# A change to a kernel

A Trainium2 kernel in raw Bass. Each change is traced through the code before it is run; then its result is given, and at the end why.

## The inputs

From the reference program:

~~~python
kernel_name = 'mk_perceiver_d1_seqx_r4_1cd5a0'
~~~

The reference program's inputs, by name, type and shape:

~~~text
x: float32 [4, 64, 256]
ctx_512: float32 [4, 1024, 128]
L0_xattn_Wq: float32 [256, 1024]
L0_xattn_Wk: float32 [128, 1024]
L0_xattn_Wv: float32 [128, 1024]
L0_xattn_Wo: float32 [1024, 256]
L0_xattn_bo: float32 [256]
L0_attn_k: float32 [2048, 256]
L0_attn_v: float32 [2048, 256]
L0_ffn_router_w: float32 [8, 256]
L0_ffn_w1: float32 [8, 256, 1024]
L0_ffn_b1: float32 [8, 1024]
L0_ffn_w2: float32 [8, 1024, 256]
L0_ffn_b2: float32 [8, 256]
~~~

## The kernel

This version passes the check below. Parts that the changes do not touch are left out, as marked.

~~~python
from contextlib import ExitStack
from math import log
import itertools
import concourse.bass as bass
from concourse import mybir
F32 = mybir.dt.float32
I32 = mybir.dt.int32
F16 = mybir.dt.float16
ALU = mybir.AluOpType
ACT = mybir.ActivationFunctionType
AX = mybir.AxisListType
P = 128
# ... lines 13 to 15 left out
WSCALE = 256.0
BELOW_ONE = 1.0 - 2.0 ** -24
VSCALE = 256.0
GSCALE = 2.0 ** 14
# ... lines 20 to 24 left out
def perceiver_kernel(nc, x, ctx_in, wq, wk, wv, wo, bo, bank_k, bank_v, router_w, w1, b1, w2, b2, out):
    B, SEQ, D = x.shape
    KEYS, CD = ctx_in.shape[1:]
# ... lines 28 to 31 left out
    E, _, HID = w1.shape
    CAP = int(SEQ * 2.0 / E) + 1
    TOK = B * SEQ
    NJ = TOK // P
    DC = D // P
    KC = KEYS // P
    MC = INNER // P
    NB = NBANK // P
    HC = HID // P
    TPB = H * SEQ // P
    TILES = B * TPB
    GT = 4
    GROUPS = TILES // GT
# ... lines 45 to 50 stand in the diff
        def sem(name):
            return stack.enter_context(nc.semaphore(name))
        x_sb = sb("x_sb", [P, NJ, D])
        xn = sb("xn", [P, NJ, D])
        x1 = sb("x1", [P, NJ, D])
        xT = sb("xT", [P, DC, TOK])
        bo_bc = sb("bo_bc", [P, D])
        region_a = sb("region_a", [P, 4096])
        wk_sb = sb("wk_sb", [P, INNER])
        region_w = sb("region_w", [P, MC * CD])
        ctx_in32 = sb("ctx_in32", [P, 2, KC, CD])
        wv_sb = sb("wv_sb", [P, INNER])
        wo_sb = sb("wo_sb", [P, MC, D])
        region_q = sb("region_q", [P, 4096])
        region_c = sb("region_c", [P, 4096])
        region_x = sb("region_x", [P, 2 * KEYS])
        region_p = sb("region_p", [P, 3 * KEYS])
        region_t = sb("region_t", [P, 8192])
        region_0 = sb("region_0", [P, 4096])
        region_1 = sb("region_1", [P, 4096])
        region_k = sb("region_k", [P, 4096])
        region_v = sb("region_v", [P, NB * D])
# ... lines 73 to 84 stand in the diff
        slot_no = sb("slot_no", [P, NJ, AS])
        count17 = sb("count17", [P, CAP], I32)
# ... lines 87 to 120 left out
        aT = region_w[:, :].rearrange("p (m t) -> p m t", m=MC)
        rb = [r.rearrange("p (m b s) -> p m b s", m=4, b=2)
# ... lines 123 to 137 stand in the diff
        actT = halves(region_t[:, 4096:8192]).rearrange("p w (j i t) -> p w j i t", j=NJ, i=NB)
        v_sb = region_k[:, :]
        v_split = halves(region_v[:, :])
# ... lines 141 to 163 stand in the diff
            return ps[:, r, n * BANK:n * BANK + width]
        def score_ps(g):
            return ps[:, 0, (g % 2) * KEYS:(g % 2 + 1) * KEYS]
        TURN0, TURN1, PV, MISC = range(4)
# ... lines 168 to 174 stand in the diff
        out_done = sem("out_done")
        pool_step = sem("pool_step")
# ... lines 177 to 181 left out
        turned = sem("turned")
# ... lines 183 to 187 left out
        small_ps, small_ok = sem("small_ps"), sem("small_ok")
        ctx_hi = sem("ctx_hi")
        ctx_lo = sem("ctx_lo")
# ... lines 191 to 205 left out
        scored = sem("scored")
# ... lines 207 to 217 left out
        vp_ps = sem("vp_ps")
        early_ps, early_out = sem("early_ps"), sem("early_out")
        vp_out = sem("vp_out")
        bank_ps = sem("bank_ps")
# ... lines 222 to 239 left out
        gather_ps = sem("gather_ps")
        gather_act = sem("gather_act")
# ... lines 242 to 258 stand in the diff
        SETUP = 2
        dma_tiles = {g for g in range(TILES - GT) if g % 3 or g == 0}
        pe_tiles = [g for g in range(TILES) if g not in dma_tiles]
        STEPS = TILES + 2
# ... lines 263 to 279 left out
        def first_unit(g):
            return SETUP + 2 * pe_tiles.index(g)
        EH = E // 2
# ... lines 283 to 291 left out
        def _(sp):
            def load_w1(e):
                n = e % RING
                if n == e:
                    if n == 0:
                        for key in staged_items[-STAGES:]:
                            sp.wait_ge(part_turned[slot(key)], turned_count(key))
# ... lines 299 to 307 stand in the diff
                    sp.wait_ge(w1_lo, DC * (n - 1))
# ... lines 309 to 315 stand in the diff
                load_w1(e)
                load_w2(e)
            sp.dma_start(x_sb[:, :, :], x.rearrange("(j b) s d -> (b s) j d", j=NJ)).then_inc(x_in, 16)
            wq_v = wq.rearrange("(c p) n -> p c n", p=P)
            sp.dma_start(wq_sb[:, :, 0:BANK], wq_v[:, :, 0:BANK]).then_inc(wq_in[0], 16)
            sp.dma_start(wk_sb[:, :], wk).then_inc(wk_in, 16)
# ... lines 322 to 328 stand in the diff
            sp.dma_start(v_sb.rearrange("p (i d) -> p i d", i=NB), bank_v.rearrange("(p i) d -> p i d", i=NB)).then_inc(v_in, 16)
            def context(b):
                sp.wait_ge(ctx_lo, b - 1)
                if b == 2:
                    sp.wait_ge(turned, 2)
                sp.dma_start(ctx_in32[:, b % 2], ctx_v[b]).then_inc(ctx_ld[b], 16)
            context(2)
            def turn_context(b):
                sp.wait_ge(ctx_lo, b + 1)
                if b >= 2:
                    sp.wait_ge(scored, TPB * (b - 1))
# ... lines 340 to 346 left out
            for g in range(TILES):
# ... lines 348 to 358 left out
                if g in k_load_at:
                    n = k_load_at[g]
                    sp.dma_start(k_sb[:, 4 * n:4 * n + 4], k_v[:, 4 * n:4 * n + 4]).then_inc(k_in[n], 16)
                if g == 13:
                    sp.dma_start(wv_sb[:, :], wv).then_inc(wv_in, 16)
                if g == 14:
# ... lines 365 to 380 stand in the diff
                sp.dma_start(out_v[j], fin[:, j]).then_inc(out_done, 16)
            sp.wait_ge(out_done, 16 * NJ)
        @block.gpsimd
        def _(pool):
            steps = 0
            def link(ins):
                nonlocal steps
                steps += 1
                ins.then_inc(pool_step, 1)
                pool.wait_ge(pool_step, steps)
# ... lines 391 to 396 left out
            pool.affine_select(out=ident[:, :], in_=ident[:, :], compare_op=ALU.not_equal, fill=1.0,
                               base=0, pattern=[[-1, P]], channel_multiplier=1).then_inc(consts, 1)
# ... lines 399 to 410 left out
            def rank_constants():
                link(pool.memset(same_batch[:, :], 0.0))
                link(pool.memset(tie_factor[:, :], 1.0))
                for n in range(P // SEQ):
                    rows = slice(n * SEQ, (n + 1) * SEQ)
                    link(pool.memset(same_batch[rows, rows], 1.0))
                    link(pool.tensor_copy(own_column[rows, :], ident[rows, rows]))
                    link(pool.affine_select(out=tie_factor[rows, :], in_=tie_factor[rows, :], compare_op=ALU.is_gt,
                                            fill=BELOW_ONE, base=1, pattern=[[1, SEQ]], channel_multiplier=-1))
                link(pool.iota(count17[:, :], pattern=[[1, CAP]], base=0, channel_multiplier=0))
                link(pool.memset(slot_no[:, :, :], -1.0))
                for j in range(NJ):
# ... lines 423 to 428 stand in the diff
                n = item_no[key]
                if n < POOL_HI:
                    pool.wait_ge(exped, key[1] + 1)
                    link(pool.tensor_copy(staged[:, slot(key), 0], src))
                else:
                    pool.wait_ge(part_hi, n - POOL_HI + 1)
                pool.tensor_tensor(staged[:, slot(key), 1], src, staged[:, slot(key), 0], ALU.subtract).then_inc(part_lo, 1)
            def value_op(n):
                piece, op = divmod(n, 3)
                cols = slice(4 * piece * D, 4 * (piece + 1) * D)
# ... lines 439 to 486 left out
            pool.tensor_tensor(lexp[:, 0, :], euler[:, 0:1].to_broadcast([P, E]), larg[:, :], ALU.pow).then_inc(lexp_pool, 1)
            pool.wait_ge(prob_ok, 1)
            for dst, row, done in ((spread_in[0], own_column, spread_pool), (own_bound[0], tie_factor, bound_pool)):
                for h in range(2):
                    es = slice(h * EH, (h + 1) * EH)
                    pool.tensor_tensor(dst[:, es], per_expert(prob[:, 0, es]), per_token(row[:, :]), ALU.mult).then_inc(done, 1)
            lo, hi = 1, 2
            pool.wait_ge(var_ok, 7)
            power()
            def tokens_lo(j):
# ... lines 497 to 512 stand in the diff
                if u >= 2:
                    pe.wait_ge(turn_dve, u - 1)
            def turn(u, blocks):
                free_unit(u)
                for dst, src, idn in blocks:
                    mm = pe.transpose(dst, src, idn)
                mm.then_inc(turned, 1)
# ... lines 520 to 618 left out
            def values(j, half):
# ... lines 620 to 623 left out
                if j == 0:
                    dst = bank(1, MISC)
# ... lines 626 to 629 left out
                else:
                    dst = bank(1, half)
# ... lines 632 to 649 left out
            def turn_x1(j):
                pe.wait_ge(normed, NJ + j + 1)
                dst = bank(1, MISC)
# ... lines 653 to 704 left out
            def gather(j):
                pe.wait_ge(own_ok, j + 1)
                pe.wait_ge(xn_lo, j + 1)
# ... lines 708 to 714 stand in the diff
                if e < 2:
# ... lines 716 to 723 left out
                if e >= 2:
                    pe.wait_ge(hid_in, 2 * (e - 1))
                for m in range(HC):
                    hid = bank(0, 2 * (e % 2) + m // 4)
                    for c in range(DC):
                        for ww, xw in PARTS:
                            mm = pe.matmul(hid[:, (m % 4) * AS + slots.start:(m % 4) * AS + slots.stop],
                                           w1_split[e % 3][:, ww, c, m * P:(m + 1) * P], xgT[:, xw, c, e, slots],
# ... lines 732 to 778 stand in the diff
                    scores(g)
# ... lines 780 to 790 stand in the diff
                    pe.wait_ge(small_ok, 1)
                    queries(4, bank(1, MISC))
# ... lines 793 to 849 left out
            expert_up(0, slice(0, SLOTS))
            expert_up(1, slice(0, SLOTS))
# ... lines 852 to 867 stand in the diff
            def copy_turned(u, dst):
                act.wait_ge(turned, u + 1)
                act.copy(dst, bank(1, u % 2)).then_inc(turn_act, 1)
            def context_hi(b):
                act.wait_ge(ctx_ld[b], 16)
                act.copy(ctx_sb[:, b, 0], ctx_in32[:, b % 2]).then_inc(ctx_hi, 1)
            def qk_hi_part(n):
                act.wait_ge(qk_ps, n + 1)
                act.mul(qt[:, 0, :, 2 * n:2 * n + 2, :], qk_banks[n].rearrange("p (b q s) -> p b q s", b=B, q=2),
                        HD ** -0.5 / WSCALE).then_inc(qk_hi, 1)
# ... lines 878 to 955 left out
            def load_table(function):
                at_ = next(loads)
# ... lines 958 to 978 left out
            def first_hi(e):
                act.wait_ge(w1_in[e % RING], 16 * (e // RING + 1))
# ... lines 981 to 984 left out
                elif e == 1:
                    act.wait_ge(vp_ps, 2)
                else:
                    act.wait_ge(scored, TILES)
                for c in range(DC):
                    if e < 2:
# ... lines 991 to 1001 stand in the diff
            for n in range(4):
# ... lines 1003 to 1010 stand in the diff
            bank_turned(1, (0,))
# ... lines 1012 to 1021 left out
            load_table(ACT.Gelu)
            gathered(1, [0])
            first_hi(2)
            for e in range(E):
                for half in range(2):
# ... lines 1027 to 1046 stand in the diff
            def link(ins):
                nonlocal steps
                steps += 1
                ins.then_inc(dve_step, 1)
                dve.wait_ge(dve_step, steps)
            def lo_part(dst, hi, src, scale=None):
                if scale:
                    return dve.scalar_tensor_tensor(out=dst, in0=src, scalar=scale, in1=hi, op0=ALU.mult,
                                                    op1=ALU.subtract)
                return dve.tensor_tensor(dst, src, hi, ALU.subtract)
# ... lines 1057 to 1082 left out
            def query_weights_lo(n):
                dve.wait_ge(wq_hi, n + 1)
                cols = slice(256 * n, 256 * (n + 1))
# ... lines 1086 to 1110 left out
            def scale_values(j, half):
                dve.wait_ge(vp_ps if j else early_ps, half + 1)
                dve.wait_ge(misc_act, 4 * j + 3 + half)
                dve.tensor_tensor(aT[:, 4 * half:4 * half + 4, :],
                                  (bank(1, half) if j else bank(1, MISC)).rearrange("p (m t) -> p m t", m=4),
                                  rb[half].rearrange("p m b s -> p m (b s)"), ALU.mult).then_inc(vp_out if j else early_out, 1)
            def x1_lo(j):
                dve.wait_ge(x1T_hi, j + 1)
                lo_part(xT_split[:, 1, :, j * P:(j + 1) * P], xT_split[:, 0, :, j * P:(j + 1) * P],
                        bank(1, MISC, D).rearrange("p (c t) -> p c t", c=DC)).then_inc(x1T_ok, 1)
            def first_lo(e, cs=range(DC)):
                for c in cs:
# ... lines 1123 to 1128 stand in the diff
                    dve.tensor_copy(xgT[:, 1, c, :, j * SLOTS:(j + 1) * SLOTS],
                                    bank(j, 2 * c + 1)[:, 0:E * SLOTS].rearrange("p (e s) -> p e s",
                                                                                 e=E)).then_inc(gather_dve, 1)
            def residual1(j):
                dve.wait_ge(wo_ps, j + 1)
                dve.wait_ge(resid, NJ)
                dve.tensor_tensor(x1[:, j, :], bank(1, MISC)[:, 0:D], x1[:, j, :], ALU.add).then_inc(x1_ok, 1)
# ... lines 1136 to 1168 left out
            def router_spread():
# ... lines 1170 to 1172 left out
                for h in range(2):
                    es = slice(h * EH, (h + 1) * EH)
                    dve.scalar_tensor_tensor(out=spread_in[1][:, es], in0=per_expert(lexp[:, 1, es]), scalar=lrec[:, 1:2],
                                             in1=per_token(own_column[:, :]), op0=ALU.mult, op1=ALU.mult).then_inc(spread_ok, 1)
                for h in range(2):
                    es = slice(h * EH, (h + 1) * EH)
# ... lines 1179 to 1182 left out
            def compare(j, h):
                nonlocal steps
                es = slice(h * EH, (h + 1) * EH)
# ... lines 1186 to 1188 left out
                dve.tensor_tensor(above[j][:, es], bank(j, 2 + h, EH * SEQ).rearrange("p (e t) -> p e t", e=EH),
                                  own_bound[j][:, es], ALU.is_gt).then_inc(dve_step, 1)
                steps += 1
                return steps
            def count(j, h, compared):
                nonlocal steps
                es = slice(h * EH, (h + 1) * EH)
                dve.wait_ge(dve_step, compared)
                dve.tensor_reduce(rank[:, j, es], above[j][:, es], AX.X, ALU.add).then_inc(dve_step, 1)
# ... lines 1198 to 1204 stand in the diff
                if g >= 10 and (g - 10) % GT == 0:
                    copy_attended((g - 10) // GT)
# ... lines 1207 to 1210 left out
                if g < TILES:
                    dve.wait_ge(scored, g + 1)
                    dve.tensor_reduce(nmax[:, g:g + 1], score_ps(g), AX.X, ALU.max, negate=True).then_inc(nmax_ok, 1)
                    dve.wait_ge(nmax_ok, g + 1)
                    dve.tensor_scalar(nbias[:, g:g + 1], nmax[:, g:g + 1], log(PSCALE), None, ALU.add).then_inc(maxed, 1)
# ... lines 1216 to 1222 stand in the diff
                    qk_lo_part(n + 1)
                if g in (1, 3):
                    query_copy((g + 3) // 2)
                if g in recip_at:
# ... lines 1227 to 1231 left out
                    dve.tensor_copy(rden_wide, rden[:, GT * k:GT * k + GT].rearrange("p (q a) -> p q a", a=1).to_broadcast([P, GT, HD])).then_inc(recip, 1)
                if g >= 2 and g - 2 not in dma_tiles:
# ... lines 1234 to 1236 left out
                    for half in range(2):
                        lo_turned(first_unit(q) + half, *(pT[:, q % TURNED, w, 4 * half:4 * half + 4, :] for w in (1, 0)))
                if g == 26:
                    ln2 = variance(x1, [0])
                if g == 27:
                    normalise(x1, [0], ln2)
# ... lines 1243 to 1248 stand in the diff
            scale_values(1, 0)
            scale_values(1, 1)
# ... lines 1251 to 1257 stand in the diff
            x2_turned(0)
            bank_turned(1, [0])
# ... lines 1260 to 1281 left out
            dve.scalar_tensor_tensor(out=prob16[:, :, :, 1], in0=prob[:, :, :], scalar=GSCALE, in1=prob16[:, :, :, 0],
                                     op0=ALU.mult, op1=ALU.subtract).then_inc(prob16_ok, 1)
            gathered(1)
            def add_b1(e):
                for half in range(2):
                    dve.wait_ge(hid_ps, 2 * e + half + 1)
                    if e >= 2:
                        dve.wait_ge(hid_ok, 2 * (e - 2) + half + 1)
                    at_ = e * HC + 4 * half
                    dve.scalar_tensor_tensor(
                        out=h_in[:, e % 2, 4 * half:4 * half + 4, :],
                        in0=bank(0, 2 * (e % 2) + half)[:, 0:4 * AS].rearrange("p (m s) -> p m s", m=4),
                        scalar=1.0 / WSCALE, op0=ALU.mult, op1=ALU.add,
# ... lines 1295 to 1317 stand in the diff
_INS = ['x', 'ctx_512', 'L0_xattn_Wq', 'L0_xattn_Wk', 'L0_xattn_Wv', 'L0_xattn_Wo', 'L0_xattn_bo', 'L0_attn_k',
        'L0_attn_v', 'L0_ffn_router_w', 'L0_ffn_w1', 'L0_ffn_b1', 'L0_ffn_w2', 'L0_ffn_b2']
# ... lines 1320 to 1338 left out
~~~

## The check

Each version is built for the chip and then run in the instruction-level simulator with its race detector on. The run must end, and the outputs must be finite and agree with the reference within bounds. A version can fail by a data race, a semaphore race, a deadlock, NaN or inf, wrong values, a read of memory that it has not written, or a refusal by the build. The simulator fills memory that was never written with NaN and refuses most reads of bytes that still belong to an earlier tile.

## Change 1, to the kernel above

~~~diff
--- before.py
+++ after.py
@@ -45,6 +45,11 @@
     SLOTS = 2 * CAP
     AS = NJ * SLOTS
     RING = 4
+    GE = 3
+    EGROUPS = [range(n, min(n + GE, E)) for n in range(0, E, GE)]
+    LAST = len(EGROUPS) - 1
+    ROWS = GE * SLOTS
+    SPLIT2 = 3
     with ExitStack() as stack:
         def sb(name, shape, dt=F32):
             return stack.enter_context(nc.sbuf_tensor(name, shape, dt))
@@ -73,12 +78,12 @@
         ident = sb("ident", [P, P])
         ident16 = sb("ident16", [P, P], F16)
         prob16 = sb("prob16", [P, NJ, E, 2], F16)
-        slot_raw = sb("slot_raw", [AS, E])
-        slot_prob = sb("slot_prob", [AS, E])
+        slot_pick = sb("slot_pick", [ROWS, GE, 2])
+        slot_prob = sb("slot_prob", [ROWS, NJ * len(EGROUPS)])
         rw_sb = sb("rw_sb", [E, D])
         rwT = sb("rwT", [P, DC, E])
-        b1_sb = sb("b1_sb", [E * HC, P])
-        b1T = sb("b1T", [P, E * HC])
+        b1_sb = sb("b1_sb", [E * HC + 2 * E, P])
+        b1T = sb("b1T", [P, E * HC + 2 * E])
         same_batch = sb("same_batch", [P, P])
         own_column = sb("own_column", [P, SEQ])
         tie_factor = sb("tie_factor", [P, SEQ])
@@ -123,15 +128,19 @@
               for r in (wk_sb[:, 0:BANK], xT[:, :, :].rearrange("p c t -> p (c t)"))]
         def halves(region, n=None):
             return region.bitcast(F16).rearrange("p (w n) -> p w n", w=2)
-        def result_ps(e):
-            return (bank(0, 0) if e == E - 1 else bank(1, 1))[0:AS, 0:D]
+        def outcome_ps(n, d):
+            es = len(EGROUPS[n])
+            dst = bank(0, 1) if n == LAST and d else bank(1, 1)[:, d * NJ * SLOTS * es:]
+            return dst[:, 0:NJ * SLOTS * es].rearrange("p (j e s) -> p j e s", j=NJ, s=SLOTS)
+        def rows_ps(n, j):
+            return (bank(0, 0) if n == LAST and j else bank(1, 0)[:, j * D:])[0:SLOTS * len(EGROUPS[n]), 0:D]
         qt = halves(region_q[:, :]).rearrange("p w (b h s) -> p w b h s", b=B, h=H)
         ctx_sb = region_c[:, :].bitcast(F16).rearrange("p (b w c d) -> p b w c d", b=B, w=2, c=KC)
         ctxT = region_x[:, :].bitcast(F16).rearrange("p (n w k) -> p n w k", n=2, w=2)
         w1_split = [halves(r).rearrange("p w (c h) -> p w c h", c=DC)
                     for r in (region_x[:, :], region_a[:, 2048:4096], region_v[:, 0:2048])]
         probs = region_p[:, :].rearrange("p (n k) -> p n k", n=3)
-        b2_bc = region_p[0:AS, 0:E * D].rearrange("p (e d) -> p e d", e=E)
+        b2T = b1T[:, E * HC:].rearrange("p (e d) -> p d e", d=2)
         pT = region_t[:, 0:TURNED * KEYS].bitcast(F16).rearrange("p (n w c q) -> p n w c q", n=TURNED, w=2, c=KC)
         staged = region_0[:, 0:STAGES * KEYS].bitcast(F16).rearrange("p (n w k) -> p n w k", n=STAGES, w=2)
         act_bank = [region_t[:, 2048 * (1 - j):2048 * (2 - j)] for j in range(NJ)]
@@ -141,23 +150,30 @@
         k_sb = region_1[:, :].rearrange("p (i d) -> p i d", i=NB)
         kT = region_1[:, :].bitcast(F16).rearrange("p (i w c n) -> p i w c n", i=4, w=2, c=DC)
         xT_split = halves(wk_sb[:, BANK:BANK + DC * TOK]).rearrange("p w (c t) -> p w c t", c=DC)
-        rings = [region_0, region_k, region_c, region_q]
+        rings = [region_0, region_k, region_q, region_c]
         w1_sb = [r[:, 0:2048].rearrange("p (c n) -> p c n", c=DC) for r in rings]
         w2_sb = [r[:, 2048:4096].rearrange("p (m d) -> p m d", m=HC) for r in rings]
+        w2_split = [halves(r).rearrange("p w (m d) -> p w m d", m=HC)
+                    for r in (ctx_in32[:, :, :, :].rearrange("p b c d -> p (b c d)"), region_p[:, 0:2048], region_a[:, 0:2048])]
         at = 0
         def carve(n):
             nonlocal at
             at += n
             return region_1[:, at - n:at]
-        own = carve(NJ * E * AS // 2).bitcast(F16).rearrange("p (j e s) -> p j e s", j=NJ, e=E)
+        own = carve(NJ * E * SLOTS // 2).bitcast(F16).rearrange("p (j e s) -> p j e s", j=NJ, e=E)
         xgT = halves(carve(DC * E * AS)).rearrange("p w (c e s) -> p w c e s", c=DC, e=E)
-        ownT = carve(TOK).bitcast(F16)[0:AS, :].rearrange("p (n t) -> p n t", n=2)
-        y_split = region_t[0:AS, 0:2 * D].bitcast(F16).rearrange("p (n w d) -> p n w d", n=2, w=2)
-        y_sb = region_t[0:AS, 2304:2304 + 2 * D].rearrange("p (n d) -> p n d", n=2)
-        ownT_last = region_t[0:AS, 2816:2816 + TOK]
+        ownT = carve(TOK).bitcast(F16)[0:ROWS, :].rearrange("p (n t) -> p n t", n=LAST)
+        ownT_last = carve(TOK)[0:SLOTS * len(EGROUPS[LAST]), :]
+        y_last = region_t[0:SLOTS * len(EGROUPS[LAST]), 2304:2304 + NJ * D].rearrange("p (j d) -> p j d", j=NJ)
+        y_split = region_t[0:ROWS, 2816:2816 + LAST * NJ * D].bitcast(F16).rearrange("p (n w j d) -> p n w j d", n=LAST, w=2, j=NJ)
+        y_cols = 2 * NJ * ROWS
+        yT = [region_t[:, 6656 + n * y_cols:6656 + n * y_cols + 2 * NJ * SLOTS * len(es)].rearrange(
+            "p (d j e s) -> p d j e s", d=2, j=NJ, s=SLOTS) for n, es in enumerate(EGROUPS)]
+        slot_all = region_t[0:ROWS, 7936:7936 + NJ * len(EGROUPS) * 2 * GE].rearrange("p (n e w) -> p n e w", e=GE, w=2)
         h_in = region_t[:, 1024:1024 + 2 * HC * AS].rearrange("p (n m s) -> p n m s", n=2, m=HC)
         h_act = region_t[:, 4096:4096 + 2 * HC * AS].rearrange("p (n m s) -> p n m s", n=2, m=HC)
-        fin = region_t[:, 6144:6144 + NJ * D].rearrange("p (j d) -> p j d", j=NJ)
+        h_split = halves(region_t[:, 5184:5184 + 2 * HC * AS]).rearrange("p w (n m s) -> p w n m s", n=2, m=HC)
+        fin = region_t[:, 0:NJ * D].rearrange("p (j d) -> p j d", j=NJ)
         xn_split = halves(region_t[:, 2 * D:2 * D + NJ * D]).rearrange("p w (j d) -> p w j d", j=NJ)
         ps = stack.enter_context(nc.psum_tensor("ps", [P, 2, 4 * BANK], F32))
         def bank(r, n, width=BANK):
@@ -168,7 +184,7 @@
         x_in, wk_in, wv_in, wo_in, bo_in = (sem(f"{n}_in") for n in ("x", "wk", "wv", "wo", "bo"))
         wq_in = [sem(f"wq_half{n}_in") for n in range(2)]
         ctx_ld = [sem(f"ctx{b}_in") for b in range(B)]
-        rw_in, b1_in, b2_in, v_in = (sem(f"{n}_in") for n in ("rw", "b1", "b2", "v"))
+        rw_in, b1_in, v_in = (sem(f"{n}_in") for n in ("rw", "b1", "v"))
         k_in = [sem(f"k_piece{n}_in") for n in range(4)]
         w1_in = [sem(f"w1_slot{n}_in") for n in range(RING)]
         w2_in = [sem(f"w2_slot{n}_in") for n in range(RING)]
@@ -242,17 +258,16 @@
         hid_ps = sem("hid_ps")
         hid_in = sem("hid_in")
         hid_ok = sem("hid_ok")
-        cleared = sem("cleared")
         prob16_ok = sem("prob16_ok")
         slot_ps, slot_read, slot_ok = sem("slot_ps"), sem("slot_read"), sem("slot_ok")
-        b2_scaled = sem("b2_scaled")
         ownT_ps = sem("ownT_ps")
         ownT_ok = sem("ownT_ok")
         y_hi, y_lo = sem("y_hi"), sem("y_lo")
         mixed_last = sem("mixed_last")
-        y_ps = sem("y_ps")
-        y_ok = sem("y_ok")
-        mixed = sem("mixed")
+        y_half, y_ps = sem("y_half"), sem("y_ps")
+        yT_ok, rows_turned = sem("yT_ok"), sem("rows_turned")
+        y_last_dve, y_last_act = sem("y_last_dve"), sem("y_last_act")
+        w2_hi, w2_lo, h_hi, h_lo = sem("w2_hi"), sem("w2_lo"), sem("h_hi"), sem("h_lo")
         fin_ok = sem("fin_ok")
         dve_step = sem("dve_step")
         act_step = sem("act_step")
@@ -299,9 +314,9 @@
                     if n == 1:
                         sp.wait_ge(v_lo, 4)
                     if n == 2:
+                        sp.wait_ge(scored, TILES)
+                    if n == 3:
                         sp.wait_ge(pv_ps, TILES)
-                    if n == 3:
-                        sp.wait_ge(scored, TILES)
                 elif n < 2:
                     sp.wait_ge(first_split, DC * (n + 1))
                 else:
@@ -309,7 +324,9 @@
                 sp.dma_start(w1_sb[n], w1[e].rearrange("(c p) n -> p c n", p=P)).then_inc(w1_in[n], 16)
             def load_w2(e):
                 n = e % RING
-                if e >= RING:
+                if RING <= e < RING + SPLIT2:
+                    sp.wait_ge(w2_lo, 2 * (e - RING + 1))
+                elif e >= RING:
                     sp.wait_ge(y_ps, e - RING + 1)
                 sp.dma_start(w2_sb[n], w2[e].rearrange("(m p) d -> p m d", p=P)).then_inc(w2_in[n], 16)
             def expert(e):
@@ -322,7 +339,8 @@
             ctx_v = ctx_in.rearrange("b (p c) d -> b p c d", c=KC)
             sp.dma_start(ctx_in32[:, 0], ctx_v[0]).then_inc(ctx_ld[0], 16)
             sp.dma_start(rw_sb[:, :], router_w).then_inc(rw_in, 16)
-            sp.dma_start(b1_sb[:, :], b1.rearrange("e (m p) -> (e m) p", p=P)).then_inc(b1_in, 16)
+            sp.dma_start(b1_sb[0:E * HC, :], b1.rearrange("e (m p) -> (e m) p", p=P)).then_inc(b1_in, 16)
+            sp.dma_start(b1_sb[E * HC:E * HC + 2 * E, :], b2.rearrange("e (m p) -> (e m) p", p=P)).then_inc(b1_in, 16)
             sp.dma_start(wq_sb[:, :, BANK:INNER], wq_v[:, :, BANK:INNER]).then_inc(wq_in[1], 16)
             sp.dma_start(bo_bc[:, :], bo.rearrange("(a d) -> a d", a=1).to_broadcast([P, D])).then_inc(bo_in, 16)
             sp.dma_start(ctx_in32[:, 1], ctx_v[1]).then_inc(ctx_ld[1], 16)
@@ -365,16 +383,16 @@
                     sp.dma_start(wo_sb[:, :, :], wo.rearrange("(m p) d -> p m d", p=P)).then_inc(wo_in, 16)
             expert(0)
             expert(1)
-            sp.wait_ge(turned, first_unit(TILES - 1) + 2)
-            sp.dma_start(b2_bc, b2.rearrange("(a e) d -> a e d", a=1).to_broadcast([AS, E, D])).then_inc(b2_in, 16)
+            expert(2)
             expert(3)
-            expert(2)
-            for e in range(RING, RING + 3):
-                load_w1(e)
-            load_w2(RING)
-            load_w1(RING + 3)
-            for e in range(RING + 1, E):
-                load_w2(e)
+            load_w1(4)
+            load_w2(4)
+            load_w1(5)
+            load_w2(5)
+            load_w2(6)
+            load_w1(6)
+            load_w1(7)
+            load_w2(7)
             out_v = out.rearrange("(j b) s d -> j (b s) d", j=NJ)
             for j in range(NJ):
                 sp.wait_ge(fin_ok, j + 1)
@@ -423,6 +441,12 @@
                     for n in range(2):
                         at_ = j * SLOTS + n * CAP
                         link(pool.tensor_copy(slot_no[64 * n:64 * n + 64, j, at_:at_ + CAP], count17[64 * n:64 * n + 64, :]))
+                link(pool.memset(slot_pick[:, :, :], 1.0 / GSCALE))
+                for w in range(2):
+                    link(pool.affine_select(out=slot_pick[:, :, w], in_=slot_pick[:, :, w], compare_op=ALU.is_gt, fill=0.0,
+                                            base=1, pattern=[[-SLOTS, GE]], channel_multiplier=1))
+                    link(pool.affine_select(out=slot_pick[:, :, w], in_=slot_pick[:, :, w], compare_op=ALU.is_gt, fill=0.0,
+                                            base=SLOTS, pattern=[[SLOTS, GE]], channel_multiplier=-1))
                 link(pool.tensor_copy(ident16[:, :], ident[:, :]))
                 pool.sem_inc(consts, 1)
             def staged_lo(key, src):
@@ -497,16 +521,15 @@
                 pool.wait_ge(xn_hi, j + 1)
                 pool.tensor_tensor(xn_split[:, 1, j, :], xn[:, j, :], xn_split[:, 0, j, :], ALU.subtract).then_inc(xn_lo, 1)
             tokens_lo(0)
-            pool.wait_ge(bank_ps, 4 * NJ)
-            for other in range(NJ):
-                pool.memset(own[:, 1 - other, :, other * SLOTS:(other + 1) * SLOTS], 0.0).then_inc(cleared, 1)
             tokens_lo(1)
-            for e in range(E - 1):
-                pool.wait_ge(y_hi, e + 1)
-                if e >= 2:
-                    pool.wait_ge(mixed, e - 1)
-                pool.tensor_tensor(y_split[:, e % 2, 1, :], y_sb[:, e % 2, :], y_split[:, e % 2, 0, :],
-                                   ALU.subtract).then_inc(y_lo, 1)
+            for e in range(SPLIT2):
+                for half in range(2):
+                    ms = slice(4 * half, 4 * half + 4)
+                    pool.wait_ge(hid_ok, 2 * e + half + 1)
+                    if e >= 2:
+                        pool.wait_ge(y_ps, e - 1)
+                    pool.tensor_tensor(h_split[:, 1, e % 2, ms, :], h_act[:, e % 2, ms, :], h_split[:, 0, e % 2, ms, :],
+                                       ALU.subtract).then_inc(h_lo, 1)
         @block.tensor
         def _(pe):
             def free_unit(u):
@@ -708,7 +731,7 @@
                 for c in range(DC):
                     for w in range(2):
                         mm = pe.matmul(bank(j, 2 * c + w)[:, 0:E * SLOTS], xn_split[:, w, j, c * P:(c + 1) * P],
-                                       own[:, j, :, j * SLOTS:(j + 1) * SLOTS],
+                                       own[:, j, :, :].rearrange("p e s -> p (e s)"),
                                        start=True, stop=True)
                         mm.then_inc(gather_ps, 1)
             def expert_up(e, slots):
@@ -732,47 +755,68 @@
                                            start=(c == 0 and ww + xw == 0), stop=(c == DC - 1 and ww == 1))
                     if m % 4 == 3 and slots.stop == AS:
                         mm.then_inc(hid_ps, 1)
+            def owned(n, j):
+                return own[:, j, EGROUPS[n].start:EGROUPS[n].stop, :].rearrange("p e s -> p (e s)")
             def slot_probs():
-                pe.wait_ge(cleared, NJ)
                 pe.wait_ge(prob16_ok, 1)
-                for e in range(E):
+                for n, es in enumerate(EGROUPS):
                     for j in range(NJ):
-                        at_ = 2 * (NJ * e + j)
-                        mm = pe.matmul(bank(0, 3)[0:AS, 480 + at_:480 + at_ + 2], own[:, j, e, :], prob16[:, j, e, :], start=True, stop=True)
+                        at_ = 480 + 2 * (NJ * es.start + j * len(es))
+                        mm = pe.matmul(bank(0, 3)[0:SLOTS * len(es), at_:at_ + 2 * len(es)], owned(n, j),
+                                       prob16[:, j, es.start:es.stop, :].rearrange("p e w -> p (e w)"), start=True, stop=True)
                 mm.then_inc(slot_ps, 1)
-            def turn_own(e):
-                if e:
-                    pe.wait_ge(ownT_ok, e)
+            def turn_own(n):
                 for j in range(NJ):
-                    mm = pe.matmul(bank(1, 0)[0:AS, j * P:(j + 1) * P], own[:, j, e, :], ident16[:, :], start=True, stop=True)
+                    dst = bank(1, 2) if n == LAST else bank(1, 0)[:, n * TOK:(n + 1) * TOK]
+                    mm = pe.matmul(dst[0:SLOTS * len(EGROUPS[n]), j * P:(j + 1) * P], owned(n, j), ident16[:, :],
+                                   start=True, stop=True)
                 mm.then_inc(ownT_ps, 1)
             def expert_down(e):
-                pe.wait_ge(w2_in[e % RING], 16 * (e // RING + 1))
-                pe.wait_ge(hid_ok, 2 * (e + 1))
-                if e == E - 1:
-                    pe.wait_ge(hid_in, 2 * (E - 1))
-                elif e:
-                    pe.wait_ge(y_ok, e)
-                for m in range(HC):
-                    mm = pe.matmul(result_ps(e), h_act[:, e % 2, m, :], w2_sb[e % RING][:, m, :],
-                                   start=(m == 0), stop=(m == HC - 1))
+                n, q = divmod(e, GE)
+                if e < SPLIT2:
+                    pe.wait_ge(w2_lo, 2 * (e + 1))
+                    pe.wait_ge(h_hi, 2 * (e + 1))
+                    parts = [(w2_split[e][:, ww], h_split[:, hw, e % 2]) for ww, hw in ((0, 0), (1, 0), (0, 1))]
+                else:
+                    pe.wait_ge(w2_in[e % RING], 16 * (e // RING + 1))
+                    pe.wait_ge(hid_ok, 2 * (e + 1))
+                    parts = [(w2_sb[e % RING], h_act[:, e % 2])]
+                if n and q == 0:
+                    pe.wait_ge(yT_ok, 2 * n)
+                for d in range(2):
+                    for k, (weight, hidden) in enumerate(parts):
+                        if k == 2:
+                            pe.wait_ge(h_lo, 2 * (e + 1))
+                        for m in range(HC):
+                            mm = pe.matmul(outcome_ps(n, d)[:, :, q, :], weight[:, m, d * P:(d + 1) * P],
+                                           hidden[:, m, :].rearrange("p (j s) -> p j s", j=NJ),
+                                           start=(m == 0 and k == 0), stop=(m == HC - 1 and k == len(parts) - 1))
+                    if e == E - 1 and d == 0:
+                        mm.then_inc(y_half, 1)
                 mm.then_inc(y_ps, 1)
-            def mix(e):
-                pe.wait_ge(ownT_ok, e + 1)
+            def turn_rows(n):
+                if n == 0:
+                    pe.wait_ge(ownT_ok, 1)
+                else:
+                    pe.wait_ge(y_lo, NJ * n)
+                for d in range(2):
+                    pe.wait_ge(yT_ok, 2 * n + d + 1)
+                    for j in range(NJ):
+                        mm = pe.transpose(rows_ps(n, j)[:, d * P:(d + 1) * P], yT[n][:, d, j].rearrange("p e s -> p (e s)"),
+                                          ident[:, :])
+                        if d:
+                            mm.then_inc(rows_turned, 1)
+            def mix(n):
+                pe.wait_ge(ownT_ok, 2)
                 for w in range(2):
-                    if w == 0:
-                        pe.wait_ge(y_hi, e + 1)
-                    else:
-                        pe.wait_ge(y_lo, e + 1)
                     for j in range(NJ):
-                        mm = pe.matmul(bank(1, 2 + j)[:, 0:D], ownT[:, e % 2, j * P:(j + 1) * P], y_split[:, e % 2, w, :],
-                                       start=(e == 0 and w == 0), stop=False)
-                mm.then_inc(mixed, 1)
+                        pe.wait_ge(y_lo if w else y_hi, NJ * n + j + 1)
+                        pe.matmul(bank(1, 2 + j)[:, 0:D], ownT[:, n, j * P:(j + 1) * P], y_split[:, n, w, j, :],
+                                  start=(n == 0 and w == 0), stop=False)
             def mix_last():
-                pe.wait_ge(ownT_ok, E)
-                pe.wait_ge(y_ok, E)
                 for j in range(NJ):
-                    pe.matmul(bank(1, 2 + j)[:, 0:D], ownT_last[:, j * P:(j + 1) * P], y_sb[:, (E - 1) % 2, :],
+                    pe.wait_ge(y_last_act if j else y_last_dve, 1)
+                    pe.matmul(bank(1, 2 + j)[:, 0:D], ownT_last[:, j * P:(j + 1) * P], y_last[:, j, :],
                               start=False, stop=True).then_inc(mixed_last, 1)
             for g in range(STEPS):
                 if g < TILES:
@@ -780,11 +824,11 @@
                 if g == 0:
                     pe.wait_ge(wkT_dve, 1)
                     pe.wait_ge(rw_ok, 1)
-                    pe.wait_ge(b1_in, 16)
+                    pe.wait_ge(b1_in, 32)
                     for c in range(DC):
                         pe.transpose(bank(1, MISC)[:, c * E:(c + 1) * E], rw_sb[:, c * P:(c + 1) * P], ident[0:E, 0:E])
-                    pe.transpose(bank(1, MISC)[:, 64:64 + E * HC], b1_sb[:, :],
-                                 ident[0:E * HC, 0:E * HC]).then_inc(small_ps, 1)
+                    pe.transpose(bank(1, MISC)[:, 64:64 + E * HC + 2 * E], b1_sb[:, :],
+                                 ident[0:E * HC + 2 * E, 0:E * HC + 2 * E]).then_inc(small_ps, 1)
                 if g == 1:
                     pe.wait_ge(q_act, 2)
                     query_keys(2, (bank(1, TURN0), bank(1, TURN1)))
@@ -852,16 +896,18 @@
             gather(1)
             slot_probs()
             expert_up(0, slice(SLOTS, AS))
-            turn_own(0)
-            pe.wait_ge(slot_read, 1)
+            for n in range(LAST + 1):
+                turn_own(n)
+            pe.wait_ge(slot_read, 2)
             for e in range(E):
                 if e + 1 < E:
                     expert_up(e + 1, slice(SLOTS if e == 0 else 0, AS))
-                if e + 1 < E:
-                    turn_own(e + 1)
+                if e and e % GE == 0:
+                    turn_rows(e // GE - 1)
                 expert_down(e)
-                if e:
-                    mix(e - 1)
+                if e and e % GE == 0:
+                    mix(e // GE - 1)
+            turn_rows(LAST)
             mix_last()
         @block.scalar
         def _(act):
@@ -991,11 +1037,23 @@
                         act.wait_ge(first_scaled, DC * e + c + 1)
                     act.mul(w1_split[e % 3][:, 0, c], w1_sb[e % RING][:, c], 1.0 if e < 2 else WSCALE).then_inc(w1_hi, 1)
             first_hi(0)
-            def result_hi(e):
-                act.wait_ge(y_ok, e + 1)
-                if e >= 2:
-                    act.wait_ge(mixed, e - 1)
-                act.copy(y_split[:, e % 2, 0, :], y_sb[:, e % 2, :]).then_inc(y_hi, 1)
+            def rows_hi(n):
+                act.wait_ge(slot_ok, 3)
+                act.wait_ge(rows_turned, NJ * (n + 1))
+                for j in range(NJ):
+                    act.mul(y_split[:, n, 0, j, :], rows_ps(n, j), slot_prob[:, NJ * n + j:NJ * n + j + 1]).then_inc(y_hi, 1)
+            def second_hi(e, pieces=range(2)):
+                act.wait_ge(w2_in[e], 16)
+                if e == 0:
+                    act.wait_ge(ctx_lo, B)
+                elif e == 1:
+                    act.wait_ge(turned, first_unit(TILES - 1) + 2)
+                else:
+                    act.wait_ge(vp_ps, 2)
+                for n in pieces:
+                    ms = slice(4 * n, 4 * n + 4)
+                    act.mul(w2_split[e][:, 0, ms, :], w2_sb[e][:, ms, :], WSCALE).then_inc(w2_hi, 1)
+            second_hi(0)
             bank_norm(0, range(4))
             load_table(ACT.Gelu)
             recip_copy(GROUPS - 1)
@@ -1003,8 +1061,11 @@
                 bank_gelu(0, n)
             bank_turned(0, (0, 1))
             bank_turned(0, (2, 3))
+            second_hi(1)
             first_hi(1)
+            second_hi(2, [0])
             x1_turned(1)
+            second_hi(2, [1])
             bank_norm(1, range(4))
             bank_gelu(1, 0)
             bank_gelu(1, 1)
@@ -1027,20 +1088,23 @@
                     act.wait_ge(hid_in, 2 * e + half + 1)
                     if e >= 2:
                         act.wait_ge(y_ps, e - 1)
+                    if e < SPLIT2:
+                        act.activation(h_split[:, 0, e % 2, 4 * half:4 * half + 4, :], h_in[:, e % 2, 4 * half:4 * half + 4, :],
+                                       ACT.Gelu).then_inc(h_hi, 1)
                     act.activation(h_act[:, e % 2, 4 * half:4 * half + 4, :], h_in[:, e % 2, 4 * half:4 * half + 4, :],
                                    ACT.Gelu).then_inc(hid_ok, 1)
                 if e == 0:
-                    act.wait_ge(b2_in, 16)
-                    act.wait_ge(slot_ok, 1)
-                act.mul(b2_bc[:, e, :], b2_bc[:, e, :], slot_prob[:, e:e + 1]).then_inc(b2_scaled, 1)
-                act.wait_ge(ownT_ps, e + 1)
-                if 2 <= e < E - 1:
-                    act.wait_ge(mixed, e - 1)
-                act.copy(ownT_last if e == E - 1 else ownT[:, e % 2, :], bank(1, 0)[0:AS, 0:TOK]).then_inc(ownT_ok, 1)
-                if e:
-                    result_hi(e - 1)
+                    act.wait_ge(ownT_ps, LAST)
+                    act.copy(ownT.rearrange("p n t -> p (n t)"), bank(1, 0)[0:ROWS, 0:LAST * TOK]).then_inc(ownT_ok, 1)
+                    act.wait_ge(ownT_ps, LAST + 1)
+                    act.copy(ownT_last, bank(1, 2)[0:SLOTS * len(EGROUPS[LAST]), 0:TOK]).then_inc(ownT_ok, 1)
+                if e and e % GE == 0:
+                    rows_hi(e // GE - 1)
                 if e + 3 < E:
                     first_hi(e + 3)
+            act.wait_ge(rows_turned, NJ * (LAST + 1))
+            act.mul(y_last[:, 1, :], rows_ps(LAST, 1),
+                    slot_prob[0:SLOTS * len(EGROUPS[LAST]), NJ * LAST + 1:NJ * LAST + 2]).then_inc(y_last_act, 1)
         @block.vector
         def _(dve):
             steps = 0
@@ -1123,6 +1187,11 @@
                     dve.wait_ge(w1_hi, DC * e + c + 1)
                     lo_part(w1_split[e % 3][:, 1, c], w1_split[e % 3][:, 0, c], w1_sb[e % RING][:, c],
                             WSCALE).then_inc(w1_lo, 1)
+            def second_lo(e, pieces=range(2)):
+                for n in pieces:
+                    dve.wait_ge(w2_hi, 2 * e + n + 1)
+                    ms = slice(4 * n, 4 * n + 4)
+                    lo_part(w2_split[e][:, 1, ms, :], w2_split[e][:, 0, ms, :], w2_sb[e][:, ms, :], WSCALE).then_inc(w2_lo, 1)
             def gathered(j):
                 for c in range(DC):
                     dve.wait_ge(gather_ps, 2 * (DC * j + c) + 2)
@@ -1198,7 +1267,7 @@
                 steps += 1
             def positions(j):
                 dve.wait_ge(dve_step, steps)
-                dve.tensor_tensor(own[:, j, :, j * SLOTS:(j + 1) * SLOTS], slot_no[:, j:j + 1, j * SLOTS:(j + 1) * SLOTS].to_broadcast([P, E, SLOTS]),
+                dve.tensor_tensor(own[:, j, :, :], slot_no[:, j:j + 1, j * SLOTS:(j + 1) * SLOTS].to_broadcast([P, E, SLOTS]),
                                   rank[:, j, :].rearrange("p (e a) -> p e a", a=1).to_broadcast([P, E, SLOTS]),
                                   ALU.is_equal).then_inc(own_ok, 1)
             for g in range(STEPS):
@@ -1216,7 +1285,11 @@
                 if g == 0:
                     dve.wait_ge(small_ps, 1)
                     dve.tensor_copy(rwT[:, :, :], bank(1, MISC, DC * E))
-                    dve.tensor_copy(b1T[:, :], bank(1, MISC)[:, 64:64 + E * HC]).then_inc(small_ok, 1)
+                    dve.tensor_copy(b1T[:, :], bank(1, MISC)[:, 64:64 + E * HC + 2 * E]).then_inc(dve_step, 1)
+                    steps += 1
+                    dve.wait_ge(dve_step, steps)
+                    scaled = b1T[:, E * HC:E * HC + 2 * SPLIT2]
+                    dve.tensor_scalar(scaled, scaled, WSCALE, None, ALU.mult).then_inc(small_ok, 1)
                 if g in (1, 3, 4):
                     n = 2 * ((g + 1) // 2) if g != 4 else 6
                     qk_lo_part(n)
@@ -1243,6 +1316,7 @@
                 if g == 29:
                     x1_lo(0)
             copy_attended(GROUPS - 2) if (STEPS - 1 - 10) // GT < GROUPS - 2 else None
+            second_lo(0)
             mean_square(0)
             copy_attended(GROUPS - 1)
             bank_turned(0, (0,))
@@ -1251,7 +1325,10 @@
             bank_turned(0, (1, 2, 3))
             residual1(1)
             normalise(x1, [1], variance(x1, [1]))
+            second_lo(1, [0])
             x1_lo(1)
+            second_lo(1, [1])
+            second_lo(2)
             mean_square(1)
             residual2(0)
             ln = variance(x2, [0])
@@ -1295,23 +1372,51 @@
                         in1=b1T[:, at_:at_ + 4].rearrange("p (m a) -> p m a", a=1).to_broadcast([P, 4, AS]),
                     ).then_inc(hid_in, 1)
             dve.wait_ge(slot_ps, 1)
-            dve.tensor_reduce(slot_raw[:, :], bank(0, 3)[0:AS, 480:480 + 4 * E].rearrange("p (e n) -> p e n", e=E), AX.X,
-                              ALU.add).then_inc(slot_read, 1)
-            dve.wait_ge(slot_read, 1)
-            dve.tensor_scalar(slot_prob[:, :], slot_raw[:, :], 1.0 / GSCALE, None, ALU.mult).then_inc(slot_ok, 1)
-            dve.wait_ge(slot_ok, 1)
+            def picked(rows, n):
+                return slot_pick[0:rows, 0:n, :].rearrange("p e w -> p (e w)").rearrange("p (a n) -> p a n", a=1)
+            slots = bank(0, 3)[:, 480:480 + 2 * NJ * E]
+            whole = NJ * LAST
+            last_rows, last_n = SLOTS * len(EGROUPS[LAST]), len(EGROUPS[LAST])
+            all_slots = slot_all[:, 0:whole].rearrange("p n e w -> p n (e w)")
+            last_slots = slot_all[0:last_rows, whole:whole + NJ, 0:last_n, :].rearrange("p n e w -> p n (e w)")
+            dve.tensor_tensor(all_slots, slots[0:ROWS, 0:whole * 2 * GE].rearrange("p (n k) -> p n k", n=whole),
+                              picked(ROWS, GE).to_broadcast([ROWS, whole, 2 * GE]), ALU.mult).then_inc(slot_read, 1)
+            dve.tensor_tensor(last_slots, slots[0:last_rows, whole * 2 * GE:].rearrange("p (n k) -> p n k", n=NJ),
+                              picked(last_rows, last_n).to_broadcast([last_rows, NJ, 2 * last_n]), ALU.mult).then_inc(slot_read, 1)
+            dve.wait_ge(slot_read, 2)
+            dve.tensor_reduce(slot_prob[:, 0:whole], all_slots, AX.X, ALU.add).then_inc(slot_ok, 1)
+            dve.tensor_reduce(slot_prob[0:last_rows, whole:whole + NJ], last_slots, AX.X, ALU.add).then_inc(slot_ok, 1)
+            dve.wait_ge(slot_ok, 2)
+            dve.tensor_scalar(slot_prob[:, 0:NJ], slot_prob[:, 0:NJ], 1.0 / WSCALE, None, ALU.mult).then_inc(slot_ok, 1)
+            dve.wait_ge(slot_ok, 3)
+            def collect(n, d):
+                es = EGROUPS[n]
+                bias = b2T[:, d, es.start:es.stop].rearrange("p (a e b) -> p a e b", a=1, b=1).to_broadcast([P, NJ, len(es), SLOTS])
+                dve.tensor_tensor(yT[n][:, d], outcome_ps(n, d), bias, ALU.add).then_inc(yT_ok, 1)
+            def rows_lo(n):
+                dve.wait_ge(y_hi, NJ * (n + 1))
+                for j in range(NJ):
+                    dve.scalar_tensor_tensor(out=y_split[:, n, 1, j, :], in0=rows_ps(n, j), scalar=slot_prob[:, NJ * n + j:NJ * n + j + 1],
+                                             in1=y_split[:, n, 0, j, :], op0=ALU.mult, op1=ALU.subtract).then_inc(y_lo, 1)
             add_b1(0)
             for e in range(E):
                 if e + 1 < E:
                     add_b1(e + 1)
+                if e and e % GE == 0:
+                    rows_lo(e // GE - 1)
                 if e + 2 < E:
                     first_lo(e + 2)
-                dve.wait_ge(y_ps, e + 1)
-                dve.wait_ge(b2_scaled, e + 1)
-                if e >= 2:
-                    dve.wait_ge(y_lo, e - 1)
-                dve.scalar_tensor_tensor(out=y_sb[:, e % 2, :], in0=result_ps(e), scalar=slot_prob[:, e:e + 1],
-                                         in1=b2_bc[:, e, :], op0=ALU.mult, op1=ALU.add).then_inc(y_ok, 1)
+                if e % GE == GE - 1:
+                    dve.wait_ge(y_ps, e + 1)
+                    for d in range(2):
+                        collect(e // GE, d)
+            dve.wait_ge(y_half, 1)
+            collect(LAST, 0)
+            dve.wait_ge(y_ps, E)
+            collect(LAST, 1)
+            dve.wait_ge(rows_turned, NJ * LAST + 1)
+            dve.tensor_scalar(y_last[:, 0, :], rows_ps(LAST, 0), slot_prob[0:last_rows, NJ * LAST:NJ * LAST + 1], None,
+                              ALU.mult).then_inc(y_last_dve, 1)
             for j in range(NJ):
                 dve.wait_ge(mixed_last, j + 1)
                 dve.tensor_tensor(fin[:, j, :], bank(1, 2 + j)[:, 0:D], x2[:, j, :], ALU.add).then_inc(fin_ok, 1)
~~~

### Trace

**Step 1. Inventory in diff order.**
- Constants: GE=3, EGROUPS, LAST, ROWS, SPLIT2=3.
- Tensors: `slot_pick` is new, `slot_prob` is reshaped, and `b1_sb`/`b1T` grow by 2E.
- PSUM views: `outcome_ps` and `rows_ps` replace `result_ps`. `b2T` replaces `b2_bc`.
- Rings: the order of region_c and region_q is swapped. `w2_split` goes on ctx_in32, region_p and region_a.
- region_1: `own` is compacted. `ownT` and `ownT_last` are carved there.
- region_t: `y_last`, `y_split`, `yT`, `slot_all`, `h_split`, `fin`.
- Semaphores: b2_in, cleared, b2_scaled, y_ok and mixed go. y_half, yT_ok, rows_turned, y_last_*, w2_hi/lo and h_hi/lo arrive.
- SP: ring waits, `load_w2`, two DMAs on `b1_in`, load order.
- Pool: `slot_pick` constants. The memset of `own` and its `bank_ps` wait go. An `h_lo` loop arrives.
- PE: grouped slot probabilities, transposes, down projection and mix.
- ACT: `second_hi`, `rows_hi`, split gelu. DVE: `second_lo`, b2 scaling, `collect`, `rows_lo`, the tail.

**Step 2. Numbers.** `count17` and the 64-row blocks give CAP=17, SEQ=64 and E=8. The views give D=256, HC=8, NJ=2, B=4, SLOTS=34 and AS=68. The groups are 0-2, 3-5 and 6-7, so LAST=2, ROWS=102 and the last group has 68 rows. `b1_sb` has 64+16=80 partitions. Net SBUF growth is about a dozen floats per partition, and net semaphores are +4.

**Step 3. region_t.** `fin` 0-512, `xn_split` 512-1024, `h_in` 1024-2112, `y_last` 2304-2816, `y_split` 2816-3840, `h_act` 4096-5184, `h_split` 5184-6272, `yT` 6656, 7064 and 7472-7744, `slot_all` 7936-7972. None overlap. Could `h_split`, `yT` or `slot_all` hit `actT` (4096-8192) while PE still reads it? Their writers follow `hid_in`, `y_ps` or `slot_ps`, which rest on PE matmuls issued after the bank products. The Trainium skill's TensorE page states that matmuls complete in program order. Closed.

**Step 4. region_1.** `own` takes 272 columns, `xgT` 1088, `ownT` 256, `ownT_last` 256: 1872 in all. The removed memset guarded off-diagonal zeros. `owned(n, j)` and the gather now use only the 34 columns that `positions(j)` writes. Pool's `tokens_lo(1)` still waits on `xn_hi`, produced by ACT writing the same xn region. The full ordering of `positions` against the kT reads lies in left-out lines, but the `own` addresses stay inside the old block.

**Step 5. Rings and SP order.** Ring 2 is now region_q with `scored`, ring 3 region_c with `pv_ps`; waits and regions moved together. `load_w2(4)`, (5), (6) wait w2_lo 2, 4, 6, the last readers of those raw weights. `load_w2(7)` misses the range 4..6 and waits y_ps 4. `load_w1(6)` and (7) wait w1_lo 2 and 4, from `first_lo(2)` and `first_lo(3)`, which need no later load. Two DMAs share `b1_in`, but PE waits for the full 32.

**Step 6. w2_split space.** ctx_in32 has 2·8·128=2048 floats, enough for two f16 halves of 2048. `second_hi(0)` waits `ctx_lo` 4, all contexts. region_p: ACT waits the last PE-transposed tile. Do Pool's reads of `probs` escape? `w2_in[1]` comes from a DMA queued on SP behind the `part_turned` waits of `load_w1(0)`, so they are ordered too. region_a[0:2048] waits `vp_ps` 2, the gate on its upper half in `first_hi(1)`; what lies there is left out.

**Step 7. Setup deadlock?** `w2_hi` runs 2, 4, 6, and `second_lo` waits 2e+n+1. ACT runs `second_hi(1)`, `first_hi(1)`, `second_hi(2,[0])`, `x1_turned(1)`, `second_hi(2,[1])`. DVE runs `second_lo(1,[0])`, `x1_lo(1)`, `second_lo(1,[1])`, `second_lo(2)`. `x1_lo(1)` needs `x1_turned(1)`, which needs `normalise`, already issued on DVE. No cycle.

**Step 8. Slot probabilities.** Columns start at 480, 486, 492, 498, 504 and 508, ending at 512. DVE reads [102, 4, 6] and [68, 2, 4], exactly the rows written. `slot_pick` keeps p ≥ 34e and p < 34(e+1), so the reduction picks hi plus lo of the row's own expert over GSCALE. Pool writes it before `pool.sem_inc(consts, 1)`; what orders DVE behind these writes is left out, though `slot_no` needs the same order. PE waits `slot_read` 2 before touching bank (0,3) again.

**Step 9. Transposed ownership.** Groups 0 and 1 fill bank (1,0) columns 0-512; group 2 goes to bank (1,2). Gather data there must be read before `expert_up(0, slice(SLOTS, AS))` can use `xgT`. `mix(0)` overwrites bank (1,2) only after `ownT_ok` 2, and `turn_rows(0)` overwrites (1,0) after `ownT_ok` 1.

**Step 10. Down projection.** For e=0, d=0, the parts (w0,h0), (w1,h0), (w0,h1) accumulate into columns j·102+q·34 with one start. The later start for d=1 clears written-bits of the bank, not data, and d=0 is complete by then. e=3 waits yT_ok 2 and e=6 waits 4, so bank (1,1) has been collected. For the last group d=1 uses bank (0,1), and rows j=1 use (0,0). Does that clobber hidden sums of expert 6? `hid_ok` 14 follows DVE's read of them, and expert 7 sits in banks 2 and 3. `y_half` lets DVE read (1,1) while PE writes (0,1): different banks.

**Step 11. Hidden split buffers.** ACT at e=2 waits y_ps 1, and PE had waited h_lo 2 before that, so Pool's reads of `h_act[0]` are done. Pool at e=2 also waits y_ps 1. At e=4 ACT's y_ps 3 covers h_lo 6.

**Step 12. Rows and scaling.** `turn_rows(1)` waits y_lo 2 and `turn_rows(2)` y_lo 4; each follows the matching `y_hi`, so ACT and DVE read bank (1,0) in turn. On the tail, rows_turned 5 gives DVE bank (1,0) while PE writes (0,0), and 6 gives ACT (0,0). Experts 0-2 carry 256 in weights; `scaled` multiplies exactly their six b2 columns, and `slot_prob[:, 0:2]` is divided by 256. The values agree. `collect` has one PSUM input and three free dimensions.

**Step 13. Main loop deadlock.** DVE blocks at e=2 on y_ps 3, having issued `add_b1(3)` and `first_lo(4)`, so PE can run `expert_up(4)`, then `turn_rows(0)`. ACT's e=3 gelu needs only add_b1(3) and y_ps 2, then `rows_hi(0)`; DVE's `add_b1(4)` precedes `rows_lo(0)`; PE's `mix(0)` follows. The e=6 trip repeats this with yT_ok 4 and y_lo 4. At the end y_half → yT_ok 5, y_ps 8 → yT_ok 6 → rows_turned 6 → `mix_last`. Every count is reached.

**Step 14. Weighing.** No printed line yields a fault. The riskiest access is `w2_split[2]` on region_a[0:2048], closed as far as printed by `act.wait_ge(vp_ps, 2)`; its former content is unseen. The forecast is a pass.

Verdict before the run: it passes the check (chance of passing: 83 in 100).

### Result

The version passed the check. It also gave the right result on a Trainium2 chip.

## Why change 1 passed

A near version failed with a data race:

~~~text
PsumBankConflict: PSUM bank conflict (core 0): DVE READ(ps) and the earlier PE WRITE(ps) both use PSUM bank 5, partitions 0-31, and nothing orders them: the earlier instruction is PE instruction #2175 and engine DVE is only synchronized with PE instructions through #2167.
Prior Instruction I-2884 :  PE Matmult out=[dt.float32@ps_set+2730:[[4096, 128], [68, 2], [1, 34]]] in=[dt.float32@region_t_set+5116:[[8192, 128], [1, 68]], dt.float32@region_c_set+3968:[[4096, 128], [1, 128]]] start_tensor_calc=False stop_tensor_calc=True tile_size=(128, 128) tile_position=(0, 0)  update:S[y_ps]++1
[cut]
~~~

From that version to this one:

~~~diff
--- before.py
+++ after.py
@@ -129,6 +129,8 @@
         def halves(region, n=None):
             return region.bitcast(F16).rearrange("p (w n) -> p w n", w=2)
-        def outcome_ps(n, cols=SLOTS):
-            return bank(1, 1)[:, 0:2 * NJ * len(EGROUPS[n]) * cols].rearrange("p (d j e s) -> p d j e s", d=2, j=NJ, s=cols)
+        def outcome_ps(n, d):
+            es = len(EGROUPS[n])
+            dst = bank(0, 1) if n == LAST and d else bank(1, 1)[:, d * NJ * SLOTS * es:]
+            return dst[:, 0:NJ * SLOTS * es].rearrange("p (j e s) -> p j e s", j=NJ, s=SLOTS)
         def rows_ps(n, j):
             return (bank(0, 0) if n == LAST and j else bank(1, 0)[:, j * D:])[0:SLOTS * len(EGROUPS[n]), 0:D]
@@ -787,5 +789,5 @@
                             pe.wait_ge(h_lo, 2 * (e + 1))
                         for m in range(HC):
-                            mm = pe.matmul(outcome_ps(n)[:, d, :, q, :], weight[:, m, d * P:(d + 1) * P],
+                            mm = pe.matmul(outcome_ps(n, d)[:, :, q, :], weight[:, m, d * P:(d + 1) * P],
                                            hidden[:, m, :].rearrange("p (j s) -> p j s", j=NJ),
                                            start=(m == 0 and k == 0), stop=(m == HC - 1 and k == len(parts) - 1))
@@ -1391,5 +1393,5 @@
                 es = EGROUPS[n]
                 bias = b2T[:, d, es.start:es.stop].rearrange("p (a e b) -> p a e b", a=1, b=1).to_broadcast([P, NJ, len(es), SLOTS])
-                dve.tensor_tensor(yT[n][:, d], outcome_ps(n)[:, d], bias, ALU.add).then_inc(yT_ok, 1)
+                dve.tensor_tensor(yT[n][:, d], outcome_ps(n, d), bias, ALU.add).then_inc(yT_ok, 1)
             def rows_lo(n):
                 dve.wait_ge(y_hi, NJ * (n + 1))
~~~

The easiest place to break is the last group's hand-over. PE signals `y_half` after its d=0 pass of the last expert and goes straight on to d=1, while DVE runs `collect(LAST, 0)` after only `dve.wait_ge(y_half, 1)`. Nothing orders that read against the d=1 matmuls, so the two must use different banks. The line that does it is `dst = bank(0, 1) if n == LAST and d else bank(1, 1)[...]`: d=0 stays in bank 5, d=1 goes to bank 1, and `collect(LAST, 1)` waits for `y_ps` to reach E.

In the near version both halves lay in `bank(1, 1)`. The message's write at ps+2730 is 5·512+170, and 170 = 136 (d=1) + 34 (q=1): expert 7's d=1 half. It is PE #2175, while DVE is ordered only through #2167; the gap of 8 is HC, the eight d=1 matmuls. The message names the read only as a DVE read of `ps`, but #2167 is then the matmul that signals `y_half`, and `collect(LAST, 0)` is the only DVE instruction between `dve.wait_ge(y_half, 1)` and `dve.wait_ge(y_ps, E)`, so it is that read.

The deciding rule comes from the PSUM page: two engines must not access one bank and quadrant at the same time, even at different columns. The message enforces it. Bank 1 is free by then: `hid_ok` 14 follows DVE's read of expert 6's sums there.

The trace in hindsight. Step 10 decided it: it follows the last group's d=1 to bank (0,1), checks that expert 6's sums there are already read, and closes on "different banks". Recounted: nine semaphores added and five removed give +4; slot columns run 480 to 512; region_1 takes 1872 columns; `rows_turned` reaches 6.

Step 14 named `w2_split[2]` on region_a as the riskiest access, but the near run points to step 10's bank.

Steps 4, 5, 6, 8 and 9 rested partly on left-out lines: the `positions` order, where `w1_lo` starts counting, region_a's earlier content, what orders DVE behind Pool's `slot_pick` writes and the gather reads. The pass settles these for the simulator, and the chip run gave the right result.

To carry over. When a change signals a consumer halfway through a producer's PSUM work and nothing orders the producer's remaining writes behind the read, check that they go to another bank or another quadrant than the one being read; disjoint columns of one bank and quadrant are not enough.
